# A change to a kernel

A Trainium2 kernel in Tile for eight cores. Each change is traced through the code before it is run; then its result is given, and at the end why.

## The inputs

From the reference program:

~~~python
kernel_name = 'mk_hybrid_d1_jaxref_r4_0144c8'
~~~

The reference program's inputs, by name, type and shape, before any split over the cores:

~~~text
L0_attn_a_x: bfloat16 [8, 1024, 256]
L0_attn_a_W_qkv: bfloat16 [768, 256]
L0_attn_a_b_qkv: bfloat16 [768]
L0_attn_a_W_o: bfloat16 [256, 256]
L0_attn_a_b_o: bfloat16 [256]
L0_attn_b_W_qkv: bfloat16 [256, 768]
L0_attn_b_W_out: bfloat16 [256, 256]
L0_attn_b_b_out: bfloat16 [256]
L0_ffn_w_gate: bfloat16 [704, 256]
L0_ffn_w_up: bfloat16 [704, 256]
L0_ffn_w_down: bfloat16 [256, 704]
~~~

## The kernel

This version passes the check below.

~~~python
import heapq
import numpy as np
import ml_dtypes
import concourse.bass as bass
from concourse import mybir
from contextlib import ExitStack
A = mybir.AluOpType
F = mybir.ActivationFunctionType
D = mybir.dt
AX = mybir.AxisListType
BF = ml_dtypes.bfloat16
NT = 8
LAG = 4
FLOOR = 1e-12 * 16384.0
def input_shard_spec():
    return {"L0_attn_a_x": (("core_a", "core_b", "hbm"), None, None)}
def _tables():
    p = np.arange(128)
    parts = {}
    parts["ident"] = np.eye(128)
    g = p % 64 == 0
    ok_prev = (p[:, None] > p[None, :]) | g[:, None] | g[None, :]
    parts["prev"] = ok_prev.astype(float)
    inv = 1.0 / 10000.0 ** (np.arange(8, dtype=np.float32) / np.float32(8))
    ang = np.arange(1024, dtype=np.float32)[None, :] * inv[(p % 16) // 2][:, None].astype(np.float32)
    parts["cos"] = np.cos(ang.astype(np.float64))
    parts["sin"] = np.sin(ang.astype(np.float64))
    hh = p // 16
    parts["hm"] = np.repeat((hh[:, None] == np.arange(8)[None, :]).astype(float)[:, :, None], 2, axis=2).reshape(128, 16)
    m = np.arange(32)
    parts["selq"] = ((p[None, :] == 64 * (m % 2)[:, None])).astype(float)
    gm = (m // 2)[:, None] == np.arange(16)[None, :]
    parts["gm"] = np.repeat(gm.astype(float)[:, :, None], 17, axis=2).reshape(32, 272)
    parts = {k: np.concatenate([a, np.zeros((128 - a.shape[0], a.shape[1]))]) for k, a in parts.items()}
    off, o = {}, 0
    for k, v in parts.items():
        off[k] = (o, v.shape[1])
        o += v.shape[1]
    tab = np.concatenate(list(parts.values()), axis=1).astype(BF)
    f = np.zeros((128, 8), np.float32)
    f[:, 0] = (hh % 2 == 0)
    f[:, 1] = (hh % 2 == 1)
    f[:, 2] = np.where(g, -30000.0, 0.0)
    f[:, 3] = -0.5
    f[:, 4] = 0.5
    return tab, off, f
def kernel(tc, ins, outs):
    nc = tc.nc
    v, g, s, t = nc.vector, nc.gpsimd, nc.scalar, nc.tensor
    bf, f32, f16, u16 = D.bfloat16, D.float32, D.float16, D.uint16
    tabnp, off, fnp = _tables()
    tabd = nc.inline_tensor(tabnp)
    fd = nc.inline_tensor(fnp)
    groups = [list(range(8))]
    with ExitStack() as es:
        cst = es.enter_context(tc.sbuf_pool(name="cst", bufs=1))
        wk = es.enter_context(tc.sbuf_pool(name="wk", bufs=2))
        pp = es.enter_context(tc.sbuf_pool(name="pp", bufs=8))
        psS = es.enter_context(tc.psum_pool(name="psS", bufs=2))
        psO = es.enter_context(tc.psum_pool(name="psO", bufs=1))
        psF = es.enter_context(tc.psum_pool(name="psF", bufs=2))
        psA = es.enter_context(tc.psum_pool(name="psA", bufs=3))
        pid = nc.sync.partition_id()
        tab = cst.tile([128, tabnp.shape[1]], bf, name="tab")
        ftab = cst.tile([128, 8], f32, name="ftab")
        X = cst.tile([128, NT, 256], bf, name="X")
        xv = ins["L0_attn_a_x"][0].rearrange("(i p) d -> p i d", p=128)
        setup = cst.tile([128, 4480], bf, name="setup")
        gqf = setup[:]
        wqkv_a = gqf[:, 0:1536].rearrange("p (a b) -> p a b", b=256)
        wo_a = gqf[:, 1536:2048].rearrange("p (a b) -> p a b", b=256)
        wgu_s = gqf[0:88, 2048:2560].rearrange("p (a b) -> p a b", b=256)
        wdn_s = gqf[0:32, 2560:3264]
        wq = gqf[0:88, 3264:3776].rearrange("p (a b) -> p a b", b=256)
        wd = gqf[0:32, 3776:4480]
        brow = cst.tile([128, 512], bf, name="brow")
        bvc = cst.tile([128, 2], bf, name="bvc")
        boa = cst.tile([1, 256], bf, name="boa")
        bob = cst.tile([128, 256], bf, name="bob")
        ba = cst.tile([128, 256], bf, name="ba")
        e0 = cst.tile([128, 128], bf, name="e0")
        v.memset(brow[:], 0.0)
        v.memset(bob[:], 0.0)
        v.memset(ba[:], 0.0)
        v.memset(e0[:], 0.0)
        v.memset(e0[0:1], 1.0)
        wqkv_b = cst.tile([128, 2, 768], bf, name="wqkv_b")
        wout_b = cst.tile([128, 2, 256], bf, name="wout_b")
        def T(name):
            o, n = off[name]
            return tab[:, o:o + n]
        ident = T("ident")
        nc.sync.dma_start(out=X[:, 0:2], in_=xv[:, 0:2])
        nc.scalar.dma_start(out=tab[:, 0:128], in_=tabd[:, 0:128])
        nc.sync.dma_start(out=wqkv_a[:], in_=ins["L0_attn_a_W_qkv"][:].rearrange("(c p) k -> p c k", p=128))
        nc.scalar.dma_start(out=ftab[:], in_=fd[:, :])
        for k, nm in enumerate(("gate", "up")):
            src = ins["L0_ffn_w_" + nm][:].rearrange("(b j) k -> j b k", j=16)
            for jj in range(2):
                nc.sync.dma_start(out=wgu_s[44 * jj:44 * jj + 44, k, :], in_=src[bass.ds(pid * 2 + jj, 1), :, :])
        src = ins["L0_ffn_w_down"][:].rearrange("(b j) k -> j b k", j=16)
        for jj in range(2):
            nc.sync.dma_start(out=wdn_s[16 * jj:16 * jj + 16, :], in_=src[bass.ds(pid * 2 + jj, 1), :, :])
        nc.scalar.dma_start(out=wo_a[:], in_=ins["L0_attn_a_W_o"][:].rearrange("(c p) k -> p c k", p=128))
        bq = ins["L0_attn_a_b_qkv"]
        nc.scalar.dma_start(out=brow[0:1], in_=bq[0:512].unsqueeze(0))
        nc.scalar.dma_start(out=bvc[:], in_=bq[512:768].rearrange("(c p) -> p c", p=128))
        nc.scalar.dma_start(out=boa[:], in_=ins["L0_attn_a_b_o"][:].unsqueeze(0))
        nc.sync.dma_start(out=X[:, 2:8], in_=xv[:, 2:8])
        nc.scalar.dma_start(out=tab[:, 128:], in_=tabd[:, 128:])
        wb = ins["L0_attn_b_W_qkv"][:].rearrange("(b j) n -> j b n", j=16)
        for c in range(2):
            for j in range(8):
                eng = nc.scalar if j % 2 else nc.sync
                eng.dma_start(out=wqkv_b[16 * j:16 * j + 16, c, :], in_=wb[8 * c + j])
        nc.scalar.dma_start(out=wout_b[:], in_=ins["L0_attn_b_W_out"][:].rearrange("(c p) k -> p c k", p=128))
        nc.scalar.dma_start(out=bob[0:1], in_=ins["L0_attn_b_b_out"][:].unsqueeze(0))
        every = cst.tile([128, NT, 8, 256], bf, name="every")
        WA = cst.tile([128, 8, 544], bf, name="WA")
        wqkvT = cst.tile([128, 2, 768], bf, name="wqkvT")
        woT = cst.tile([128, 2, 256], bf, name="woT")
        def pmA(shape, dt):
            return psA.tile(shape, dt, name="mA", tag="mA")
        pmB = pmA
        def pmF(shape, dt):
            return psF.tile(shape, dt, name="mF", tag="mF")
        def tr_weights(src, nch, dst):
            for c in range(2):
                for b in range(0, nch, 6):
                    n = min(6, nch - b)
                    ps = pmF([128, 1024], bf)
                    for q in range(n):
                        t.transpose(ps[:, 128 * q:128 * q + 128], src[:, b + q, 128 * c:128 * c + 128], ident)
                    nc.any.tensor_copy(dst[:, c, 128 * b:128 * (b + n)], ps[:, :128 * n])
        Va = cst.tile([128, NT, 16, 17], bf, name="Va")
        Vb = cst.tile([128, NT, 16, 17], bf, name="Vb")
        Ka = cst.tile([128, NT, 2, 128], bf, name="Ka")
        QmA = [cst.tile([128, 2, 8, 128], bf, name="QmA%d" % k) for k in range(2)]
        QmB = [cst.tile([128, 2, 8, 128], bf, name="QmB%d" % k) for k in range(2)]
        og = cst.tile([128, 272], bf, name="og")
        QKG = cst.tile([128, 4, NT, 16], bf, name="QKG")
        QKB = cst.tile([128, NT, 4, 128], bf, name="QKB")
        VG = cst.tile([128, 2, 8, 17], bf, name="VG")
        wsw = cst.tile([128, 2, 512], bf, name="wsw")
        def quant(dst, src, nb, P, k6, key, vj, rstd=None):
            am = wk.tile([128, nb], f32, name="am" + key)
            s2 = wk.tile([128, nb], f32, name="s2" + key)
            rs = wk.tile([128, nb], bf, name="rs" + key)
            sb = wk.tile([128, nb], bf, name="sb" + key)
            v16 = wk.tile([128, nb * 16], f16, name="v16" + key)
            v.tensor_reduce(am[:P], src, axis=AX.X, op=A.max, apply_absolute_value=True)
            if rstd is None:
                v.tensor_scalar(s2[:P], am[:P], 16384.0 / 6.0, 1e-12 * 16384.0 / k6, op0=A.mult, op1=A.max)
                g.tensor_scalar(sb[:P], am[:P], k6 * 16384.0 / 6.0, 1e-12 * 16384.0, op0=A.mult, op1=A.max)
            else:
                v.tensor_scalar(s2[:P], am[:P], 16384.0 / 6.0, rstd[1], op0=A.mult, op1=A.max)
                v.tensor_scalar(sb[:P], s2[:P], rstd[0], FLOOR, op0=A.mult, op1=A.mult)
            with nc.allow_low_precision(reason="bf16 block scales"):
                v.reciprocal(rs[:P], s2[:P])
            if vj:
                vv = v16[:P].rearrange("p (j b) -> p j b", b=nb)
                sj, dj = src.rearrange("p b j -> p j b"), dst.rearrange("p b j -> p j b")
                rb, sbb = rs[:P].unsqueeze(1).to_broadcast([P, 16, nb]), sb[:P].unsqueeze(1).to_broadcast([P, 16, nb])
            else:
                vv = v16[:P].rearrange("p (b j) -> p b j", j=16)
                sj, dj = src, dst
                rb, sbb = rs[:P].unsqueeze(2).to_broadcast([P, nb, 16]), sb[:P].unsqueeze(2).to_broadcast([P, nb, 16])
            yield 0.9
            v.tensor_tensor(vv, sj, rb, op=A.mult)
            vb = v16[:P].bitcast(u16)
            v.tensor_scalar(vb, vb, 255.0, None, op0=A.add)
            yield 0.8
            v.tensor_scalar(vb, vb, 0xFE00, None, op0=A.bitwise_and)
            v.tensor_tensor(dj, vv, sbb, op=A.mult)
            yield 0.8
        def run(gen):
            for _ in gen:
                pass
        share = cst.tile([128, 544], bf, name="share")
        def prep_ffn():
            for k in range(2):
                run(quant(wq[:, k].rearrange("p (j b) -> p b j", b=16),
                          wgu_s[:, k].rearrange("p (b j) -> p b j", j=16), 16, 88, 1.0, "x2", False))
            ps = pmF([128, 1024], bf)
            for k in range(2):
                for kc in range(2):
                    q = 2 * k + kc
                    t.transpose(ps[:, 88 * q:88 * q + 88], wq[:, k, 128 * kc:128 * kc + 128], ident[:88, :88])
            nc.any.tensor_copy(share[:, 0:352], ps[:, 0:352])
            run(quant(wd[:].rearrange("p (j b) -> p b j", b=44), wdn_s[:].rearrange("p (b j) -> p b j", j=16), 44, 32, 1.0, "h2", False))
            ps = pmF([128, 1024], bf)
            for kc in range(6):
                P = 128 if kc < 5 else 64
                t.transpose(ps[:P, 32 * kc:32 * kc + 32], wd[:, 128 * kc:128 * kc + P], ident[:32, :32])
            nc.any.tensor_copy(share[:, 352:512], ps[:, 0:160])
            nc.any.tensor_copy(share[0:64, 512:544], ps[0:64, 160:192])
            g.memset(share[64:128, 512:544], 0.0)
        def wgu_rhs(k, c, hf):
            o = 176 * k + 88 * c
            return WA[:, 4 * hf:4 * hf + 4, o:o + 88]
        def wdn_rhs(kc, P, natural):
            w = WA[:P, :, 352 + 32 * kc:352 + 32 * kc + 32]
            if natural:
                return w.rearrange("p r (two b) -> p b r two", b=16)
            return w
        def perm(ap):
            return ap.rearrange("p (b j) -> p j b", j=16)
        def ln_stats(x, key):
            st = wk.tile([128, 6], f32, name="st" + key)
            mv = wk.tile([128, 2], f32, name="mv" + key)
            rr = wk.tile([128, 2], f32, name="rr" + key)
            v.bn_stats(st[:], x)
            v.bn_aggr(mv[:], st[:])
            n = 2 if key[0] == "f" else 1
            v.tensor_scalar(mv[:, 1:2], mv[:, 1:2], 1e-5, None, op0=A.add)
            g.tensor_tensor(rr[:, 0:n], mv[:, 1:2].to_broadcast([128, n]), ftab[:, 3:3 + n], op=A.pow)
            return mv, rr
        def transpose2(src, key, pm):
            ps = pm([128, 1024], bf)
            for c in range(2):
                t.transpose(ps[:, 128 * c:128 * c + 128], src[:, 128 * c:128 * c + 128], ident)
            xT = wk.tile([128, 2, 128], bf, name="xT" + key)
            nc.any.tensor_copy(xT[:].rearrange("p a b -> p (a b)"), ps[:, 0:256])
            return xT
        pend = []
        def pop():
            pend.pop(0)()
        def attn_block(j, Qm, Kt, Vt, O, mask, first, last):
            for r in range(4):
                c, hh = r // 2, 4 * (r % 2)
                S = psS.tile([128, 4, 128], f32, name="S")
                t.matmul(S[:], Kt(j, c), Qm[:, c, hh:hh + 4, :], start=True, stop=True)
                P = pp.tile([128, 4, 128], bf, name="P")
                s.activation(P[:].rearrange("p a b -> p (a b)"), S[:].rearrange("p a b -> p (a b)"), F.Exp, scale=0.25)
                if mask == "diag":
                    g.affine_select(out=P[:], in_=P[:], pattern=[[0, 4], [1, 128]], base=0, channel_multiplier=-1,
                                    compare_op=A.is_ge, fill=0.0)
                elif mask == "prev":
                    PREV.tensor_tensor(P[:], P[:], T("prev").unsqueeze(1).to_broadcast([128, 4, 128]), op=A.mult)
                def mm2(P=P, r=r):
                    for q in range(4):
                        h = 4 * r + q
                        t.matmul(O[:, h, :], P[:, q, :], Vt[:, j, h, :], start=(first and h == 0), stop=last, skip_group_check=True)
                yield 0.5
                pend.append(mm2)
                while len(pend) > 4:
                    pop()
        def diag_q(Qm, Q):
            for h in range(8):
                nc.sync.dma_start(out=Qm[16 * h:16 * h + 16, :, h, :], in_=Q[16 * h:16 * h + 16])
        PREV = g
        def norm(O, key):
            rc = wk.tile([128, 16], f32, name="rc" + key)
            v.reciprocal(rc[:], O[:, :, 16])
            on = wk.tile([128, 16, 16], bf, name="on" + key, bufs=3)
            v.tensor_tensor(on[:], O[:, :, 0:16], rc[:].unsqueeze(2).to_broadcast([128, 16, 16]), op=A.mult)
            return on
        def finish_attn(on, wT, bias, xres, dst, key, pm):
            yield 0.8
            oT = transpose2(on[:].rearrange("p a b -> p (a b)"), "o" + key, pm)
            yield 0.8
            ps = pm([128, 512], f32)
            o = ps[:, 0:256]
            t.matmul(o, e0[:], perm(bias[:]), start=True, stop=False)
            t.matmul(o, ident, xres, start=False, stop=False)
            for c in range(2):
                t.matmul(o, oT[:, c], perm(wT[:, c, :]), start=False, stop=(c == 1))
            nc.any.tensor_copy(dst[:], o)
            yield 0.8
        def A_prep(i):
            xn = wk.tile([128, 256], bf, name="xna")
            mv, rr = ln_stats(X[:, i, :], "a")
            v.tensor_scalar(xn[:], X[:, i, :], mv[:, 0:1], rr[:, 0:1], op0=A.subtract, op1=A.mult)
            xT = transpose2(xn[:], "a", pmA)
            Q = wk.tile([128, 2, 128], bf, name="Qa")
            ps = pmA([128, 512], f32)
            for m in range(4):
                o = ps[:, 128 * m:128 * m + 128]
                if m < 2:
                    t.matmul(o, brow[:, 128 * m:128 * m + 128], e0[:], start=True, stop=False)
                for c in range(2):
                    t.matmul(o, wqkvT[:, c, 128 * m:128 * m + 128], xT[:, c], start=(m >= 2 and c == 0), stop=(c == 1))
            nc.any.tensor_copy(Q[:].rearrange("p a b -> p (a b)"), ps[:, 0:256])
            diag_q(QmA[i % 2], Q)
            Q2 = QmA[i % 2]
            nc.any.tensor_copy(Ka[:, i].rearrange("p a b -> p (a b)"), ps[:, 256:512])
            ps = pmA([128, 512], f32)
            for c in range(2):
                t.matmul(ps[:, 0:256], xT[:, c], wqkvT[:, c, 512:768], start=(c == 0), stop=(c == 1))
            nc.any.tensor_copy(Va[:, i, :, 0:16], ps[:, 0:256].rearrange("p (h d) -> p h d", d=16))
            Q2a[i] = Q2
        Q2a = {}
        def A_job(i, done):
            O = psO.tile([128, 16, 17], f32, name="O")
            for k, j in enumerate([i] + list(range(i))):
                yield from attn_block(j, Q2a[i], lambda j, c: Ka[:, j, c, :], Va, O, "diag" if j == i else None, k == 0, k == i)
                if k == 0 and i + 1 < NT:
                    A_prep(i + 1)
            pend.append(lambda: done(norm(O, "a")))
        def F_stage(x1, dst, last, key):
            mv, rr = ln_stats(x1[:], "f" + key)
            xc = wk.tile([128, 256], bf, name="xc" + key)
            v.tensor_scalar(xc[:], x1[:], mv[:, 0:1], 1.0 / FLOOR, op0=A.subtract, op1=A.mult)
            yield 1.2
            xq = wk.tile([128, 256], bf, name="xq" + key)
            yield from quant(xq[:].rearrange("p (j b) -> p b j", b=16), xc[:].rearrange("p (j b) -> p b j", b=16), 16, 128,
                             1.0, "x" + key, True, rstd=(rr[:, 0:1], rr[:, 1:2]))
            xT = transpose2(xq[:], "f" + key, pmF)
            yield 0.8
            h = wk.tile([128, 704], bf, name="h" + key)
            for hf in range(2):
                pg = pmF([128, 512], f32)
                pu = pmF([128, 512], f32)
                for k, ps in ((0, pg), (1, pu)):
                    for c in range(2):
                        t.matmul(ps[:, 0:352], xT[:, c], wgu_rhs(k, c, hf), start=(c == 0), stop=(c == 1))
                th = wk.tile([128, 352], bf, name="th" + key)
                s.activation(th[:], pg[:, 0:352], F.Tanh, scale=0.5)
                a = wk.tile([128, 352], f32, name="aa")
                v.scalar_tensor_tensor(a[:], th[:], 1.0, pg[:, 0:352], op0=A.add, op1=A.mult)
                v.tensor_tensor(h[:, 352 * hf:352 * hf + 352], a[:], pu[:, 0:352], op=A.mult)
                yield 1.8
            hq = wk.tile([128, 768], bf, name="hq" + key)
            g.memset(hq[:, 704:768], 0.0)
            yield from quant(hq[:, 0:704].rearrange("p (j b) -> p b j", b=44), h[:].rearrange("p (j b) -> p b j", b=44), 44, 128, 0.5, "h" + key, True)
            ps = pmF([128, 1024], bf)
            for kc in range(6):
                t.transpose(ps[:, 128 * kc:128 * kc + 128], hq[:, 128 * kc:128 * kc + 128], ident)
            hT = wk.tile([128, 6, 128], bf, name="hT" + key)
            nc.any.tensor_copy(hT[:].rearrange("p a b -> p (a b)"), ps[:, 0:768])
            yield 1.2
            ps = pmF([128, 512], f32)
            o = ps[:, 0:256]
            t.matmul(o, ident, x1[:].rearrange("p (j b) -> p b j", b=16) if last else x1[:], start=True, stop=False)
            for kc in range(6):
                t.matmul(o, hT[:, kc], wdn_rhs(kc, 128, last), start=False, stop=(kc == 5))
            nc.any.tensor_copy(dst[:], o)
            yield 1.4
        def B_prep(i, x2):
            xn = wk.tile([128, 256], bf, name="xnb")
            mv, rr = ln_stats(x2[:], "b")
            v.tensor_scalar(xn[:], x2[:], mv[:, 0:1], rr[:, 0:1], op0=A.subtract, op1=A.mult)
            yield 1.8
            xT = transpose2(xn[:], "b", pmB)
            yield 0.8
            m1 = wk.tile([128, 4, 128], bf, name="m1")
            m2 = wk.tile([128, 4, 128], bf, name="m2")
            for w, md, tb in ((wqkv_b, m1, "cos"), (wsw, m2, "sin")):
                ps = pmB([128, 512], f32)
                for m in range(4):
                    for c in range(2):
                        t.matmul(ps[:, 128 * m:128 * m + 128], w[:, c, 128 * m:128 * m + 128], xT[:, c], start=(c == 0), stop=(c == 1))
                v.tensor_tensor(md[:], ps[:].rearrange("p (a b) -> p a b", b=128),
                                T(tb)[:, 128 * i:128 * i + 128].unsqueeze(1).to_broadcast([128, 4, 128]), op=A.mult)
                yield 0.8
            QK = QKB[:, i]
            v.tensor_tensor(QK, m1[:], m2[:], op=A.add)
            while i >= 2 and i - 2 not in bdone:
                yield 0.5
            Q2 = QmB[i % 2]
            diag_q(Q2, QK[:, 0:2])
            Q2b[i] = Q2
            gl = QK.rearrange("p m (a b) -> p m a b", b=64)[:, :, :, 0]
            hm = T("hm").rearrange("p (h two) -> p h two", two=2)
            for m in range(4):
                g.tensor_tensor(QKG[:, m, i, :].rearrange("p (h two) -> p h two", two=2),
                                gl[:, m].unsqueeze(1).to_broadcast([128, 8, 2]), hm, op=A.mult)
            ps = pmB([128, 512], f32)
            for c in range(2):
                t.matmul(ps[:, 0:256], xT[:, c], wqkv_b[:, c, 512:768], start=(c == 0), stop=(c == 1))
            nc.any.tensor_copy(Vb[:, i, :, 0:16], ps[:, 0:256].rearrange("p (h d) -> p h d", d=16))
            yield 1.5
        Q2b = {}
        def B_job(i, done):
            O = psO.tile([128, 16, 17], f32, name="O")
            if i >= 2:
                tt = i - 2
                for h in range(8):
                    nc.sync.dma_start(out=VG[16 * tt + 2 * h:16 * tt + 2 * h + 2, :, h, :],
                                      in_=Vb[0:128:64, tt].rearrange("p (c h) d -> p c h d", c=2)[:, :, h, :])
            Q = QKB[:, i, 0:2]
            kb = lambda j, c: QKB[:, j, 2 + c, :]
            if i >= 1:
                yield from attn_block(i - 1, Q2b[i], kb, Vb, O, "prev", True, False)
            yield from attn_block(i, Q2b[i], kb, Vb, O, "diag", i == 0, i < 2)
            if i >= 2:
                n = i - 1
                ps = pmB([128, 512], f32)
                for c in range(2):
                    t.matmul(ps[:, 128 * c:128 * c + 128], QKG[:, 2 + c].rearrange("p a b -> p (a b)"), Q[:, c], start=True, stop=True)
                Pg = wk.tile([128, 2, 128], bf, name="Pg")
                s.activation(Pg[:].rearrange("p a b -> p (a b)"), ps[:, 0:256], F.Exp, scale=0.25)
                yield 0.5
                ps = pmB([128, 512], f32)
                for j in range(n):
                    for c in range(2):
                        t.matmul(ps[:, 32 * j + 16 * c:32 * j + 16 * c + 16], QKB[:, j, 2 + c], QKG[:, c, i, :], start=True, stop=True)
                Pq = wk.tile([128, 6, 32], bf, name="Pq")
                s.activation(Pq[:, 0:n].rearrange("p a b -> p (a b)"), ps[:, 0:32 * n], F.Exp, scale=0.25, bias=ftab[:, 2:3])
                yield 0.5
                while pend:
                    pop()
                for c in range(2):
                    t.matmul(O[:, 8 * c:8 * c + 8, :].rearrange("p a b -> p (a b)"), Pg[:, c],
                             VG[:, c].rearrange("p a b -> p (a b)"), start=False, stop=False, skip_group_check=True)
                ps = pmB([128, 512], f32)
                for j in range(n):
                    t.matmul(ps[0:32, 0:272], Pq[:, j], Vb[:, j].rearrange("p a b -> p (a b)"), start=(j == 0), stop=(j == n - 1))
                v.tensor_tensor(og[0:32], ps[0:32, 0:272], T("gm")[0:32], op=A.mult)
                def last():
                    t.matmul(O[:].rearrange("p a b -> p (a b)"), T("selq"), og[:], start=False, stop=True, skip_group_check=True)
                    done(norm(O, "b"))
                pend.append(last)
            else:
                pend.append(lambda: done(norm(O, "b")))
        g.memset(Va[:, :, :, 16:17], 1.0)
        for q in QmA:
            v.memset(q[:], 0.0)
        tr_weights(wqkv_a, 6, wqkvT)
        tr_weights(wo_a, 2, woT)
        ps = pmF([128, 512], f32)
        for c in range(2):
            t.matmul(ps[0:1, 0:256], bvc[:, c:c + 1], woT[:, c, :], start=(c == 0), stop=(c == 1))
        v.tensor_tensor(ba[0:1], ps[0:1, 0:256], boa[:], op=A.add)
        def setup_b():
            g.memset(Vb[:, :, :, 16:17], 1.0)
            g.memset(QKG[:], 0.0)
            g.memset(og[:], 0.0)
            for q in QmB:
                g.memset(q[:], 0.0)
            g.memset(VG[:], 0.0)
            for c in range(2):
                we = wqkv_b[:, c, 0:512].rearrange("p (a two) -> p a two", two=2)
                se = wsw[:, c].rearrange("p (a two) -> p a two", two=2)
                g.tensor_scalar(se[:, :, 0], we[:, :, 1], -1.0, 0.0, op0=A.mult, op1=A.add)
                g.tensor_scalar(se[:, :, 1], we[:, :, 0], 1.0, 0.0, op0=A.mult, op1=A.add)
        with tc.collective(replica_groups=groups, shared_outs=[every[:], WA[:]], sems=NT + 1) as cc:
            A_prep(0)
            heap = []
            seq = [0]
            def spawn(at, gen):
                heapq.heappush(heap, (at, seq[0], gen))
                seq[0] += 1
            now = [0.0]
            ready = set()
            bdone = {}
            def ffn_weights():
                yield 0.0
                prep_ffn()
                cc.remote_dma_broadcast_einops(WA[:], share[:], remote_sem=cc.sems[NT], repeat="R p f -> S p R f")
                cc.wait_inc(cc.sems[NT], 16, acquire=[WA[:]])
                yield 4.0
                setup_b()
            def attn_lane():
                a, b = 0, 0
                while a < NT or b < NT:
                    if a < NT and not (b in ready and a - b >= LAG):
                        i = a
                        a += 1
                        yield from A_job(i, lambda on, i=i: spawn(now[0] + 0.5, chain(i, on)))
                    elif b in ready:
                        i = b
                        b += 1
                        yield from B_job(i, lambda on, i=i: bdone.__setitem__(i, on))
                    else:
                        while pend:
                            pop()
                        yield 0.5
                while pend:
                    pop()
            def chain(i, on):
                x1 = wk.tile([128, 256], bf, name="x1", bufs=4)
                yield from finish_attn(on, woT, ba, perm(X[:, i, :]), x1, "a", pmA)
                x2 = wk.tile([128, 256], bf, name="x2", bufs=6)
                yield from F_stage(x1, x2, False, "1")
                yield from B_prep(i, x2)
                ready.add(i)
                while i not in bdone:
                    yield 0.5
                x3 = wk.tile([128, 256], bf, name="x3", bufs=4)
                yield from finish_attn(bdone[i], wout_b, bob, x2[:], x3, "b", pmB)
                x4 = wk.tile([128, 256], bf, name="x4", bufs=3)
                yield from F_stage(x3, x4, True, "2")
                cc.remote_dma_broadcast_einops(every[:, i], x4[:], remote_sem=cc.sems[i], repeat="R p f -> S p R f")
                cc.wait_inc(cc.sems[i], 16, acquire=[every[:, i]])
                nc.sync.dma_start(out=outs[0][:, 128 * i:128 * i + 128, :].rearrange("r p f -> p r f"), in_=every[:, i])
            spawn(0.0, attn_lane())
            spawn(3.0, ffn_weights())
            while heap:
                now[0], _, gen = heapq.heappop(heap)
                try:
                    dt = next(gen)
                except StopIteration:
                    continue
                spawn(now[0] + dt, gen)
~~~

## The check

Each version is built for the chip and then run in the instruction-level simulator with its race detector on. The run must end, and the outputs must be finite and agree with the reference within bounds. A version can fail by a data race, a semaphore race, a deadlock, NaN or inf, wrong values, a read of memory that it has not written, or a refusal by the build. The simulator fills memory that was never written with NaN and refuses most reads of bytes that still belong to an earlier tile. Tile gives a tile its slot at its first write; tiles of one tag take their slots in the order in which the code first writes them, while other ready work may be reordered; a deadlock over slots is found when the kernel is built.

## Change 1, to the kernel above

~~~diff
--- before.py
+++ after.py
@@ -10,7 +10,7 @@
 AX = mybir.AxisListType
 BF = ml_dtypes.bfloat16
 NT = 8
-LAG = 4
+LAG = 9
 FLOOR = 1e-12 * 16384.0
 def input_shard_spec():
     return {"L0_attn_a_x": (("core_a", "core_b", "hbm"), None, None)}
@@ -355,11 +355,6 @@
                 yield 0.8
             QK = QKB[:, i]
             v.tensor_tensor(QK, m1[:], m2[:], op=A.add)
-            while i >= 2 and i - 2 not in bdone:
-                yield 0.5
-            Q2 = QmB[i % 2]
-            diag_q(Q2, QK[:, 0:2])
-            Q2b[i] = Q2
             gl = QK.rearrange("p m (a b) -> p m a b", b=64)[:, :, :, 0]
             hm = T("hm").rearrange("p (h two) -> p h two", two=2)
             for m in range(4):
@@ -369,6 +364,11 @@
             for c in range(2):
                 t.matmul(ps[:, 0:256], xT[:, c], wqkv_b[:, c, 512:768], start=(c == 0), stop=(c == 1))
             nc.any.tensor_copy(Vb[:, i, :, 0:16], ps[:, 0:256].rearrange("p (h d) -> p h d", d=16))
+            while i >= 2 and i - 2 not in bdone:
+                yield 0.5
+            Q2 = QmB[i % 2]
+            diag_q(Q2, QK[:, 0:2])
+            Q2b[i] = Q2
             yield 1.5
         Q2b = {}
         def B_job(i, done):
~~~

### Trace

1. Hunk 1: `LAG = 4` becomes 9; it is read only in `attn_lane`. Hunk 2: in `B_prep`, the poll on `bdone`, the choice `QmB[i % 2]`, `diag_q` and `Q2b[i] = Q2` are removed after the `QK` add. Hunk 3: the same lines return after the `Vb[:, i]` copy, before `yield 1.5`. Touched: the trace order of A and B jobs, the lifetimes of wk tags, QmB, and the order against QKG, mA and Vb. No shape or semaphore changes.

2. Moved block: does anything need Q2b or QmB earlier? `B_job` reads `Q2b[i]` only once `b in ready`, and `ready.add(i)` follows all of `B_prep`. The diagonal DMA sources `QK[:, 0:2]`, private to i in QKB. QKG[:, m, i] and Vb[:, i] are also indexed by i, so writing them ahead of the poll overwrites no earlier block. QmB's off-diagonal zeros come from `setup_b`, still traced early. QmB[i % 2] is rewritten only after bdone[i-2], and Tile tracks its accesses. Closed.

3. Can the Python polls stall each other? `attn_lane` takes A while `a < NT and not (b in ready and a - b >= LAG)`. With a at most 7 inside the test, a-b never reaches 9, so A jobs 0..7 all precede B job 0. Then B 0 and B 1 run. Chain 2 needs bdone[0], popped during B 1. If b is not ready, the else arm empties `pend`. The heap drains, so tracing ends.

4. What lives longer? x2 has `bufs=6`. Chain i writes it at the end of its first F_stage, reads it in `B_prep`, and last reads it as xres in `finish_attn(bdone[i], wout_b, bob, x2[:], ...)`. Before B 0 finishes there may be eight x2 tiles. x2 of chain 6 takes the slot of some earlier chain's x2, and none of those is released before chain 0's second finish_attn.

5. Is that only a delay, since other work may be reordered? The x2[0] release must not itself lie behind x2[6]. Shared tag: `pmB = pmA`, tag mA, 3 slots, whose first writes keep code order. The question is whether B_prep(6) writes an mA tile before chain 0's second finish_attn does.

6. Clock. A_job(i) takes 4(i+1) yields of 0.5, so it starts at i(i+1): A 6 runs 42–56, A 7 56–72. At A 6's end pend holds four mm2 and its done. Appends at 56.5, 57, 57.5 and 58 pop two, one, one, then done: chain 6 is spawned for 58.5.

7. Chain 6: finish_attn yields 2.4. F_stage yields 1.2, 2.5, 0.8, 3.6, 2.5, 1.2, then copies into x2 at 58.5+14.2 = 72.7, then yields 1.4. B_prep starts at 74.1: `ln_stats(x2[:], "b")` and xn; after `yield 1.8`, at 75.9, `transpose2(xn[:], "b", pmB)` writes an mA tile. The poll stands later and does not hold it back.

8. Chain 0: B 0 runs 72–74, B 1 from 74. The done of B 0 is popped on the fourth append, at 76. Chain 0 polls every 0.5, so it wakes at 76 to 76.5; finish_attn yields 0.8 before its transpose (about 76.8 to 77.3) and 0.8 more before the mA tile into which `t.matmul(o, ident, xres, ...)` reads x2[0] (about 77.6 to 78.1). Both follow 75.9 by a clear margin.

9. The cycle: x2[6] needs a slot, the earliest to be freed being x2[0]'s; that release needs chain 0's xres matmul; its mA tile must be first written after B_prep(6)'s transpose tile; that transpose needs xn, hence x2[6]. Other ready work cannot break this, as mA order is fixed and B_prep(6) reads x2[6] directly. Earlier B_prep tiles (chains 0..5) all fit their six slots.

10. Does the old lag avoid it? At LAG 4, B 0 is taken once a-b is 4 and block 0 is ready, so x2[0] is finished with long before chain 6; six slots match the passing code.

11. Remaining: x1 and x4 are released within their chains; x3 comes only after bdone. The collective semaphores are unchanged. No unwritten read appears. The certain fault is the slot cycle between x2 and mA, found while building; forecast a deadlock.

Verdict before the run: it deadlocks (chance of passing: 4 in 100).

### Result

The version deadlocked.

~~~text
concourse.bass_interp.DeadlockException: Deadlock detected!
Tile hq2_3795 (needed by I-3796, InstMemset from kernel.py::324) is waiting for a slot of tag 'hq2' (without tag= or offset=, a tile's tag is its name) of pool 'wk' (bufs=2); all of that tag's slots are held by hq2_3336, hq2_3544.
Tile x2_2476 (needed by I-2795, BassInstAnyTensorCopy from kernel.py::337) is waiting for a slot of tag 'x2' (without tag= or offset=, a tile's tag is its name) of pool 'wk' (bufs=6); all of that tag's slots are held by x2_1281, x2_1691, x2_2092, x2_523, x2_680, x2_916.
Tile O_3188 (needed by I-3293, InstMatmult from kernel.py::243) is waiting for a slot of tag 'O' (without tag= or offset=, a tile's tag is its name) of pool 'psO' (bufs=1); all of that tag's slots are held by O_2973.
Tile P_3435 (needed by I-3436, InstActivation from kernel.py::234) is waiting for a slot of tag 'P' (without tag= or offset=, a tile's tag is its name) of pool 'pp' (bufs=8); all of that tag's slots are held by P_3199, P_3227, P_3242, P_3247, P_3281, P_3299, P_3312, P_3331.
Tile S_3475 (needed by I-3476, InstMatmult from kernel.py::232) is waiting for a slot of tag 'S' (without tag= or offset=, a tile's tag is its name) of pool 'psS' (bufs=2); all of that tag's slots are held by S_3433, S_3440.
If the tiles on a line above must be live at the same time, raise bufs= for their tag or give some of them another tag.
Core 0, ins I-2828, InstBNStats from kernel.py::212 deadlocked waiting for instruction I-2795, BassInstAnyTensorCopy from kernel.py::337 to complete in instruction I-2828
Core 0, ins I-2829, InstBNStatsAggregate from kernel.py::213 deadlocked waiting for instruction I-2828, InstBNStats from kernel.py::212 to complete in instruction I-2829
Core 0, ins I-2830, InstTensorScalarPtr from kernel.py::215 deadlocked waiting for instruction I-2829, InstBNStatsAggregate from kernel.py::213 to complete in instruction I-2830
[cut]
~~~

## Trying a fix

Step 9 already found it. x2_2476 is chain 6's tile: its copy I-2795 finds all six x2 slots held, by x2_523 up to x2_2092, and I-2828, the BNStats of B_prep(6), waits for that copy. The hq2, O, P and S lines are likely consequences; the message is cut.

~~~diff
--- before.py
+++ after.py
@@ -472,5 +472,5 @@
                 x1 = wk.tile([128, 256], bf, name="x1", bufs=4)
                 yield from finish_attn(on, woT, ba, perm(X[:, i, :]), x1, "a", pmA)
-                x2 = wk.tile([128, 256], bf, name="x2", bufs=6)
+                x2 = wk.tile([128, 256], bf, name="x2", bufs=8)
                 yield from F_stage(x1, x2, False, "1")
                 yield from B_prep(i, x2)
~~~

There are only NT = 8 chains with one x2 each, so with eight slots no x2 waits for a release and the cycle through mA is cut; LAG 9 and the moved block stay. Two more slots cost 1024 bytes per partition on a total of roughly 187 kB, below the usable 208 KiB. B_prep holds no other wk or PSUM tile over the poll. The remaining risk is a second slot cycle hidden among the later B jobs. Chance of passing: 90 in 100.

The patched version passed the check.

The run confirms that eight x2 slots remove the build's slot cycle, and no second cycle showed; the patched version was not run on a chip. The patch cures the fault for the check, adds no order, and keeps `LAG = 9` and the moved block. It gives up 1024 bytes per partition. The space total was not reported, and no smaller count, such as seven slots, was tried.

## Why change 1 failed

The deciding rule is the check's own: tiles of one tag are first written in code order, and a tile gets its slot at its first write. A wait for a slot is therefore harmless only if some holder's last use needs nothing that itself waits, by data or by the order of a tag, for the waiting tile.

With `LAG = 4`, A 4 ends at 30 by the trace's clock and B job 0 starts there, so x2 of chain 0 was read long before chain 6 wrote its own. The moved `diag_q` block is innocent: chain 6's transpose precedes the poll at either place.

On a chip. The build stops while the instructions are being ordered, so no program exists and nothing reaches a chip.

The trace in hindsight. The forecast was right, by a cause that the runs bear out. Steps 6 to 9 decided it, and their clock recounts correctly.

Step 4 is false in "Before B 0 finishes there may be eight x2 tiles". Chain 7 is spawned at 74.5 and writes x2 at 88.7, while `bdone[0]` comes at 76, so seven are traced by then; seven already exceed six slots.

The first result settles the wait for x2. The mA edge of step 9 rests on the stated tag-order rule and is not named in the printed message. In the patched version x2 never waits for a slot, so the cycle is cut at that edge, while the order over mA stays as it was.

To carry over. When a lag between producer and consumer jobs is raised, count how many tiles of each tag are first written before the oldest one's last read, against `bufs`. Then check whether that read needs anything that waits for the newest tile, such as a tile of a shared tag queued behind the newest tile's own consumer.
